# A change to a kernel

A Trainium2 kernel in raw Bass. Each change is traced through the code before it is run; then its result is given, and at the end why.

## The inputs

From the reference program:

~~~python
kernel_name = 'mk_xattn_ffn_d1_seqx_r8_3e4707'
~~~

The reference program's inputs, by name, type and shape:

~~~text
x: float32 [32, 64, 512]
ctx_4096: float32 [32, 64, 512]
pos_BxS2: int32 [32, 64]
mask_BxSxS2_ik0: int32 [32, 64, 64]
L0_xattn_Wq: float32 [512, 4096]
L0_xattn_Wk: float32 [512, 1024]
L0_xattn_Wv: float32 [512, 1024]
L0_xattn_Wo: float32 [4096, 512]
L0_ffn_weight: float32 [512, 512]
L0_ffn_bias: float32 [512]
L0_ffn_gate_w: float32 [8, 512]
L0_ffn_in_channel_scale: float32 [8, 512]
L0_ffn_out_channel_scale: float32 [8, 512]
~~~

## The kernel

This version passes the check below. Parts that the changes do not touch are left out, as marked.

~~~python
import concourse.bass as bass
from concourse import mybir
from contextlib import ExitStack
F32 = mybir.dt.float32
F32R = mybir.dt.float32r
I32 = mybir.dt.int32
ALU = mybir.AluOpType
ACT = mybir.ActivationFunctionType
AX = mybir.AxisListType
def attention_ffn(nc, x, ctx_in, pos, mask, wq, wk, wv, wo, ffn_w, ffn_bias, gate_w, in_scale, out_scale,
                  rope, out):
    B, S, E = x.shape
    D = 128
    H, KVH = wq.shape[1] // D, wk.shape[1] // D
    HG = H // KVH
    NE = gate_w.shape[0]
    MAXPOS = rope.shape[0]
    P = 128
    EC = E // P
    QT = 4
    TILES = B * S // P
    PAIRS = TILES // QT
    BT = PAIRS * P
    SLOTS = QT * KVH
    KQ = 1 + HG
    PROJ = KQ + 1
    CH = PROJ + HG
# ... lines 28 to 30 left out
    DUOS = PAIRS // 2
# ... lines 32 to 36 left out
    assert CH == 2 * RING and PROJ % WRING == 0 and BT == 512 and 2 * S == P and KVH == TJ + PAIRS + 2
    x_t = x.rearrange("(n b) s e -> n (b s) e", b=2)
# ... lines 39 to 44 left out
    stack = ExitStack()
    with stack:
        def sb(name, shape, dt=F32):
            return stack.enter_context(nc.sbuf_tensor(name, shape, dt))
        def sem(name):
            return stack.enter_context(nc.semaphore(name))
        xT_hi, xT_lo = (sb(n, [P, EC, 2 * BT], F32R) for n in ("xT_hi", "xT_lo"))
        cT_hi, cT_lo = (sb(n, [P, EC, 2 * BT], F32R) for n in ("cT_hi", "cT_lo"))
        acc = sb("acc", [P, 2 * PAIRS, E])
        cosT, sinT = sb("cosT", [P, 2 * BT]), sb("sinT", [P, 2 * BT])
        w_hi, w_lo = (sb(n, [P, WRING, EC, P], F32R) for n in ("w_hi", "w_lo"))
        wo_hi, wo_lo = (sb(n, [P, HG, E], F32R) for n in ("wo_hi", "wo_lo"))
        raw = sb("raw", [P, RING, E])
        qT = sb("qT", [P, HG // 2, 2 * BT])
        kT = sb("kT", [P, BT])
        vT = sb("vT", [P, BT])
        v_hi, v_lo = (sb(n, [P, PAIRS, D], F32R) for n in ("v_hi", "v_lo"))
        oT_hi, oT_lo = (sb(n, [P, PAIRS, HG, P], F32R) for n in ("oT_hi", "oT_lo"))
# ... lines 63 to 75 stand in the diff
        pos_one, pos_first = sb("pos_one", [P, 1], I32), sb("pos_first", [P, PAIRS], I32)
        s_stat, s_mv = sb("s_stat", [P, PAIRS, 6]), sb("s_mv", [P, PAIRS, 2])
        s_var, s_rstd = sb("s_var", [P, PAIRS]), sb("s_rstd", [P, PAIRS])
        half = sb("half", [P, PAIRS])
        x_stat, f_stat = sb("x_stat", [P, 6]), sb("f_stat", [P, 6])
        x_mv, f_mv = sb("x_mv", [P, 2]), sb("f_mv", [P, 2])
# ... lines 82 to 84 left out
        sgnT = sb("sgnT", [P, EC, E], F32R)
        in_sc, out_sc = sb("in_sc", [P, E], F32R), sb("out_sc", [P, E], F32R)
        route, routeT = sb("route", [P, P]), sb("routeT", [P, P], F32R)
        rexp = sb("rexp", [P, NE])
        rmax, rsum, rrec = sb("rmax", [P, 1]), sb("rsum", [P, 1]), sb("rrec", [P, 1])
        bias_b = sb("bias_b", [P, E])
        y = sb("y", [P, E])
        xs_hi, xs_lo = sb("xs_hi", [P, E], F32R), sb("xs_lo", [P, E], F32R)
        four_tiles = qT[:, :, :].rearrange("p a (b n) -> p (a b) n", n=E)
# ... lines 94 to 106 stand in the diff
                self.bank, self.tile, self.tile_T = bank, tile, tile_T
                self.route, self.routeT, self.rexp = route, routeT, rexp
                self.rmax, self.rsum, self.rrec = rmax, rsum, rrec
                self.xs_hi, self.xs_lo, self.y = xs_hi, xs_lo, y
        in_slot = FfnBuffers(f_stat[:, :], f_mv[:, :], f_var[:, :], f_rstd[:, :], aux[:, :], f_tile[:, :], fT[:, :], route[:, :], routeT[:, :], rexp[:, :],
                             rmax[:, :], rsum[:, :], rrec[:, :], xs_hi[:, :], xs_lo[:, :], y[:, :])
        at_end = [FfnBuffers(s_stat[:, p, :], s_mv[:, p, :], s_var[:, p:p + 1], s_rstd[:, p:p + 1],
                             [aux, sc_ps, tr_ps, o_ps[0]][p][:, :], raw[:, p, :], four_tiles[:, p, :],
                             swp[:, 0, bass.ts(p, P)], cT_hi[:, p, 0:P], rows[:, 32 * p:32 * p + NE],
                             rows[:, P + 4 * p:P + 4 * p + 1], rows[:, P + 4 * p + 1:P + 4 * p + 2],
                             rows[:, P + 4 * p + 2:P + 4 * p + 3],
                             xT_hi[:, p, E:2 * E], xT_lo[:, p, E:2 * E],
                             (cosT if p < 2 else sinT)[:, bass.ts(p % 2, E)]) for p in range(PAIRS)]
        assert QT % 2 == 0
        last_wo_hi, last_wo_lo = xT_hi[:, :, 0:E], xT_lo[:, :, 0:E]
# ... lines 122 to 124 left out
        x_in, c_in, rows_in, mask_in, res_in = (sem(n) for n in ("x_in", "c_in", "rows_in", "mask_in", "res_in"))
# ... lines 126 to 138 left out
        probs_tr, pT_h, pT_l = sem("probs_tr"), sem("pT_h"), sem("pT_l")
        pv_done, o_hi, o_lo, added, fill_ok = (sem(n) for n in ("pv_done", "o_hi", "o_lo", "added", "fill_ok"))
        pos_ok, rows_tr, rope_ok = sem("pos_ok"), sem("rows_tr"), sem("rope_ok")
        x_st1, x_st2, x_st3, x_st4, xn_ok = (sem(n) for n in ("x_st1", "x_st2", "x_st3", "x_st4", "xn_ok"))
        x_tr, x_hi, x_lo, c_tr, c_hi, c_lo = (sem(n) for n in ("x_tr", "x_hi", "x_lo", "c_tr", "c_hi", "c_lo"))
        f_st1, f_st2, f_st3, f_st4, fn_ok = (sem(n) for n in ("f_st1", "f_st2", "f_st3", "f_st4", "fn_ok"))
        fn_tr, fn_T, lg_done, rm_ok, re_ok, rr_ok = (sem(n) for n in ("fn_tr", "fn_T", "lg_done", "rm_ok", "re_ok", "rr_ok"))
        rt_ok, rt_tr, rt_hi, rt_lo = (sem(n) for n in ("rt_ok", "rt_tr", "rt_hi", "rt_lo"))
        isc_done, xs_ok, xs_h, xs_l, osc_done, osc_ok = (sem(n) for n in ("isc_done", "xs_ok", "xs_h", "xs_l", "osc_done", "osc_ok"))
        f_done, biased, y_mul, y_ok = (sem(n) for n in ("f_done", "biased", "y_mul", "y_ok"))
        LAST_STEPS, PRODUCT_STEP = 10, 6
        block = stack.enter_context(nc.Block())
        class Slot:
            def __init__(self, q, g, ffn, intake, residual=False):
                self.q, self.g = q, g
                self.U = q * KVH + g
                n = self.U if isinstance(self.U, int) else None
                self.number = n
                self.proj = n is None or n < SLOTS
                self.attn = n is None or 1 <= n <= SLOTS
                self.wo = n is None or n >= 2
                self.first_attn, self.first_proj = n == 1, n == 0
# ... lines 161 to 166 stand in the diff
                self.new_mask = isinstance(g, int) and g == 0 and (n is None or 0 < n < SLOTS)
        last_attention = Slot(QT, 0, False, False)
        def last_tile(p):
            return TILES - PAIRS + p, PAIRS + p, at_end[p]
        def run_slots(eng, slot, last_step, newest_first=False):
# ... lines 172 to 185 left out
        def quarter(eng, slot, q, has_ffn, has_intake):
            first = isinstance(q, int) and q == 0
# ... lines 188 to 195 left out
        def jobs_of(s):
            i = s.g - TJ
            t = tile_in(s, i if s.residual else s.g if isinstance(s.g, int) else s.g - PAIRS) if s.intake else None
            f = ((s.q - 1) * PAIRS + i, (1 - s.side) * PAIRS + i) if s.ffn else None
            return t, f, tile_in(s, i) if s.residual else None
        def loads_of(s):
            return FIRST_STREAM if s.first_proj else STREAM if s.proj else [PROJ + h for h in range(HG)]
        def ring_use(s, n):
            return (n % RING, n // RING + 1) if s.first_proj else ((n - HG) % RING, 2 * s.U + (n - HG) // RING + 1)
        def split_count(s, n):
            return n + 1 if s.first_proj else s.U * CH - HG + n + 1
# ... lines 207 to 210 left out
        def one(tile):
            return slice(tile, tile + 1) if isinstance(tile, int) else bass.ds(tile, 1)
        def span(start, n):
            return slice(start, start + n) if isinstance(start, int) else bass.ds(start, n)
        def row(buffer, tile):
            return buffer[:, one(tile), :].rearrange("p a n -> p (a n)")
        def row_of(dram, t):
            return dram[bass.ds(t, 1)].rearrange("a p n -> (a p) n")
        def by_chunk(bank):
            return bank[:, :].rearrange("p (c n) -> p c n", n=P)
# ... lines 221 to 227 stand in the diff
            h = j - 1
            dst = qT[:, h // 2, :].rearrange("p (b a s) -> p b a s", a=2, s=S)[:, :, h % 2, :]
            return dst, lambda ap: ap.rearrange("p (b s) -> p b s", s=S)
        def flat2(buffer):
            return buffer[:, :, :].rearrange("p b n -> p (b n)")
        def wait_alone(eng, semaphore, count):
            eng.wait_ge(semaphore, count)
# ... lines 235 to 247 stand in the diff
                    else:
                        grp = s.g
                    if not (s.first_proj and n < RING):
                        sp.wait_ge(wsplit_lo, split_count(s, n) - RING)
                    if c < PROJ:
                        src = (wk_c[:, :, bass.ts(grp, D)] if c == 0 else
                               wv_c[:, :, bass.ts(grp, D)] if c == PROJ - 1 else
                               wq_c[:, :, bass.ts(grp * HG + (c - 1), D)])
                        sp.dma_start(raw[:, r, :].rearrange("p (c n) -> p c n", n=P), src).then_inc(raw_in[r], 16)
                    else:
                        sp.dma_start(raw[:, r, :], wo[bass.ts(grp * HG + (c - PROJ), D), :]).then_inc(raw_in[r], 16)
                    if s.first_proj and n == 0:
                        for p in range(2):
                            sp.dma_start(acc[:, p, :], row_of(x_t, p)).then_inc(x_first_in[p], 16)
                if s.first_proj:
                    load_constants()
            def load_mask(q):
                for h in range(2):
                    sp.dma_start(msk[h * S:(h + 1) * S, :, :].rearrange("s n (b t) -> s n b t", b=2),
                                 mask_t[bass.ds(q * PAIRS, PAIRS)].rearrange("n s b t -> s n b t")).then_inc(mask_in, 16)
            def load_constants():
                sp.dma_start(fw, ffn_w.rearrange("(c p) n -> p c n", p=P)).then_inc(fw_in, 16)
                load_mask(0)
                sp.wait_ge(zeros_ok, 4)
                sp.dma_start(gate_raw[0:NE, :], gate_w).then_inc(gate_in, 16)
                for k in range(3):
                    sp.dma_start(in_raw[32 * k:32 * k + NE, :], in_scale).then_inc(sc_in, 16)
                    sp.dma_start(out_raw[32 * k:32 * k + NE, :], out_scale).then_inc(sc_in, 16)
# ... lines 276 to 282 stand in the diff
                    sp.wait_ge(gate_tr, 1)
                if s.new_mask:
                    sp.wait_ge(masked, s.U * DUOS)
                    load_mask(s.q)
                if s.number == SLOTS:
                    for h in range(HG):
                        r, _ = ring_use(s, h)
                        sp.wait_ge(wsplit_lo, split_count(s, h) - RING)
                        sp.dma_start(raw[:, r, :], wo[bass.ts((KVH - 1) * HG + h, D), :]).then_inc(raw_in[r], 16)
            for p in range(2):
                sp.dma_start(c_first[:, p, :], row_of(ctx_t, p)).then_inc(c_first_in[p], 16)
            run_slots(sp, slot, lambda s, step, p: None)
        @block.gpsimd
        def _(pool):
            def gather_rows(dst, positions):
                return nc.gpsimd.indirect_dma_start(dst, None, rope, bass.IndirectOffsetOnAxis(ap=positions, axis=0))
# ... lines 299 to 305 left out
            def split_lo(s, n):
                c, (r, _) = loads_of(s)[n], ring_use(s, n)
                pool.wait_ge(wsplit_hi, split_count(s, n))
                if c < PROJ:
                    hi, lo = (flat(w[:, rank(s, c) % WRING, :, :]) for w in (w_hi, w_lo))
                else:
                    hi, lo = (wo_hi, wo_lo) if s.proj else (last_wo_hi, last_wo_lo)
                    hi, lo = hi[:, c - PROJ, :], lo[:, c - PROJ, :]
                nc.gpsimd.tensor_tensor(lo, raw[:, r, :], hi.bitcast(F32), ALU.subtract).then_inc(wsplit_lo, 1)
            def rope_sum(s, j):
                pool.wait_ge(sin_done, s.U * KQ + j + 1)
                pool.wait_ge(cos_done, s.U * KQ + j + 1)
                dst, by_batch = rope_out(j)
                nc.gpsimd.tensor_tensor(dst, dst, by_batch(swp[:, j % 2, :]), ALU.add).then_inc(roped, 1)
# ... lines 320 to 331 left out
            def xs_lo_split(f, b):
                pool.wait_ge(xs_h, f + 1)
                nc.gpsimd.tensor_tensor(b.xs_lo, b.tile_T, b.xs_hi.bitcast(F32), ALU.subtract).then_inc(xs_l, 1)
            def add_residual(f, place, b):
                wait_alone(pool, y_mul, f + 1)
                nc.gpsimd.tensor_tensor(b.y, b.y, row(acc, place), ALU.add).then_inc(y_ok, 1)
            def first_projections(s):
                second = Slot(0, 1, False, False)
                for n in range(3, PROJ):
                    split_lo(s, n)
                    rope_sum(s, n - 3)
                split_lo(second, 0)
                rope_sum(s, KQ - 2)
                split_lo(second, 1)
                rope_sum(s, KQ - 1)
            def slot(s):
                t, f, residual = jobs_of(s)
                if s.first_proj:
                    return first_projections(s)
                if s.intake:
                    gather(t[0])
                    x_root(t[0])
                if s.ffn:
                    f_root(f[0], in_slot)
                if s.proj:
                    for n in range(2 if s.first_attn else 0, 3):
                        split_lo(s, n)
                if s.ffn:
                    add_bias(*f)
                if s.proj:
                    split_lo(s, 3)
                    split_lo(s, 4)
                    rope_sum(s, 0)
                    rope_sum(s, 1)
# ... lines 366 to 378 stand in the diff
                if s.number == 1:
                    pool.wait_ge(bias_in, 16)
                if s.new_mask:
                    wait_alone(pool, exped, s.U * DUOS)
                    nc.gpsimd.memset(scores[:, :, :], MASKED).then_inc(fill_ok, 1)
                if s.number == SLOTS:
                    for n in range(HG):
                        split_lo(s, n)
            def last_step(s, step, p):
                f, place, b = last_tile(p)
                if step == 0 and p == 0:
                    wait_alone(pool, roped, SLOTS * KQ)
                    nc.gpsimd.memset(swp[:, 0, :], 0.0).then_inc(route_ok, 1)
# ... lines 392 to 397 left out
                if step == 5:
                    xs_lo_split(f, b)
# ... lines 400 to 419 left out
        def _(act):
            def copy(dst, src):
                return nc.scalar.activation(dst, src, ACT.Copy)
            def scaled(dst, src):
                return nc.scalar.activation(dst, src, ACT.Copy, scale=ROOT_SCALE)
            def split_hi(s, n):
                c, (r, use) = loads_of(s)[n], ring_use(s, n)
                act.wait_ge(raw_in[r], 16 * use)
                if c < PROJ:
                    k = rank(s, c)
                    if not (s.first_proj and k < WRING):
                        act.wait_ge(proj_done, s.U * PROJ + k - WRING + 1)
                    hi = flat(w_hi[:, k % WRING, :, :])
                elif s.proj:
                    if s.wo:
                        act.wait_ge(outproj_done, (s.U - 1) * PAIRS)
                    hi = wo_hi[:, c - PROJ, :]
                else:
                    hi = last_wo_hi[:, c - PROJ, :]
                copy(hi, raw[:, r, :]).then_inc(wsplit_hi, 1)
            def v_in_rows(s):
                act.wait_ge(v_tr, s.U)
                if not s.first_attn:
                    act.wait_ge(pv_done, (s.U - 1) * DUOS)
                copy(flat2(v_hi), V_BANK[:, :]).then_inc(v_h, 1)
            def exp_duo(s, d, part=range(8)):
# ... lines 446 to 452 stand in the diff
                if 7 in part:
                    last.then_inc(exped, 1)
# ... lines 455 to 463 stand in the diff
                    act.wait_ge(outproj_done, (s.U - 2) * PAIRS + p + 1)
                copy(oT_hi[:, p, :, :].rearrange("p h (b s) -> p b h s", b=2), heads_of_o(p)).then_inc(o_hi, 1)
            def v_out(s):
                act.wait_ge(proj_done, s.U * PROJ + rank(s, PROJ - 1) + 1)
                if not s.first_proj:
                    act.wait_ge(v_tr, s.U)
                copy(vT[:, :], proj_bank(s, PROJ - 1)[:, :]).then_inc(vT_ok, 1)
            def c_split(t, place):
                act.wait_ge(c_tr, t + 1)
                copy(cT_hi[:, :, span(place * P, P)], by_chunk(aux)).then_inc(c_hi, 1)
# ... lines 474 to 477 left out
            def x_split(t, place):
                act.wait_ge(x_tr, t + 1)
                copy(xT_hi[:, :, span(place * P, P)], by_chunk(aux)).then_inc(x_hi, 1)
            def f_transposed(f, b):
                act.wait_ge(fn_tr, f + 1)
                copy(b.tile_T, b.bank).then_inc(fn_T, 1)
# ... lines 484 to 486 left out
            def route_hi(f, b):
                act.wait_ge(rt_tr, f + 1)
                copy(b.routeT, b.bank[:, 0:P]).then_inc(rt_hi, 1)
            def xs_split(f, b):
                act.wait_ge(xs_ok, f + 1)
                copy(b.xs_hi, b.tile_T).then_inc(xs_h, 1)
            def out_scales(f, b):
                act.wait_ge(osc_done, f + 1)
                if b is in_slot:
                    act.wait_ge(out_done, 16 * (f + 1))
                copy(b.y, b.bank).then_inc(osc_ok, 1)
            def store(f, b):
                act.wait_ge(y_ok, f + 1)
                nc.scalar.dma_start(row_of(out_t, f), b.y).then_inc(out_done, 16)
            def load_residual(t, place):
                nc.scalar.dma_start(row(acc, place), row_of(x_t, t)).then_inc(res_in, 16)
            def attend_last(s):
                for n in range(HG):
                    split_hi(s, n)
# ... lines 506 to 508 left out
                pT_hi_split(s, 0)
                exp_duo(s, 1, range(4, 8))
                out_hi(s, 0)
                out_hi(s, 1)
                pT_hi_split(s, 1)
            def first_attention(s):
                ffn_constants()
                split_hi(s, 2)
                v_in_rows(s)
                split_hi(s, 3)
                exp_duo(s, 0)
                split_hi(s, 4)
                split_hi(s, 5)
                exp_duo(s, 1)
                split_hi(s, 6)
# ... lines 524 to 536 stand in the diff
                split_hi(s, 4)
                act.wait_ge(fw_in, 16)
                for c in range(EC):
                    nc.scalar.activation(fw[:, c, :], fw[:, c, :], ACT.Sign).then_inc(fw_sgn, 1)
                split_hi(s, 5)
                act.wait_ge(sc_in, 16 * 6)
                copy(in_sc[:, :], in_raw[:, :]).then_inc(sc_hi, 1)
                copy(out_sc[:, :], out_raw[:, :]).then_inc(sc_hi, 1)
                second = Slot(0, 1, False, False)
                split_hi(second, 0)
                split_hi(second, 1)
            def slot(s):
                t, f, residual = jobs_of(s)
# ... lines 550 to 553 left out
                if s.first_attn:
                    return first_attention(s)
                if s.proj:
                    split_hi(s, 0)
                    split_hi(s, 1)
                if s.attn:
                    v_in_rows(s)
                if s.proj:
                    split_hi(s, 2)
                if s.intake:
                    c_split(*t)
                if s.ffn:
                    f_transposed(f[0], in_slot)
                if s.attn:
# ... lines 568 to 573 stand in the diff
                if s.ffn:
                    router_exp(f[0], in_slot)
                if s.proj:
# ... lines 577 to 601 stand in the diff
                if s.residual:
                    load_residual(*residual)
            def last_step(s, step, p):
                f, _, b = last_tile(p)
                if step == 0 and p == 1:
                    out_hi(last_attention, 2)
                    out_hi(last_attention, 3)
                piece = [None, f_transposed, router_exp, route_hi, xs_split, out_scales, None, None, None, store][step]
                if piece:
                    piece(f, b)
            def ffn_constants():
                act.wait_ge(gate_tr, 1)
                copy(gateT[:, :, :], by_chunk(GATE_BANK)[:, :, 0:NE]).then_inc(gate_ok, 1)
                for c in range(EC):
                    act.wait_ge(fw_tr, c + 1)
                    copy(sgnT[:, c, :], SGN_BANK[c][:, :]).then_inc(fw_ok, 1)
            def first_quarter():
                for p in range(PAIRS):
                    act.wait_ge(c_tr, p + 1)
                    copy(cT_hi[:, :, bass.ts(p, P)], by_chunk(C_BANK[p])).then_inc(c_hi, 1)
                    if p == 1:
                        split_hi(first_slot, 0)
                split_hi(first_slot, 1)
                split_hi(first_slot, 2)
                for p in range(PAIRS):
                    act.wait_ge(x_tr, p + 1)
                    copy(xT_hi[:, :, bass.ts(p, P)], by_chunk(X_BANK[p])).then_inc(x_hi, 1)
                for i in range(PAIRS // 2):
                    act.wait_ge(rows_tr, 2 * i + 2)
                    scaled(cosT[:, bass.ts(i, 2 * P)], ROWS_BANK[i][:, 0:2 * P])
                    scaled(sinT[:, bass.ts(i, 2 * P)], ROWS_BANK[i][:, 2 * P:4 * P]).then_inc(rope_ok, 2)
            nc.scalar.dma_start(pos_i[:, :], pos.rearrange("(n b) s -> (b s) n", b=2),
                                allow_slow_non_contiguous=True).then_inc(pos_in, 16)
            for p in (2, 3):
                nc.scalar.dma_start(c_first[:, p, :], row_of(ctx_t, p)).then_inc(c_first_in[p], 16)
            for p in (2, 3):
                nc.scalar.dma_start(acc[:, p, :], row_of(x_t, p)).then_inc(x_first_in[p], 16)
# ... lines 639 to 644 left out
        def _(dve):
            def lo_of(dst, src, hi):
                return nc.vector.tensor_tensor(dst, src, hi.bitcast(F32), ALU.subtract)
# ... lines 648 to 651 left out
            def soft_a(s, d):
                n = (s.U - 1) * DUOS + d
                if d == 0 and isinstance(s.g, int) and s.g == 1:
# ... lines 655 to 658 left out
                nc.vector.copy_predicated(
                    sc.rearrange("p i (a n) -> p i a n", a=2),
                    msk[:, 2 * d:2 * d + 2, :].unsqueeze(2).to_broadcast([P, 2, 2, P]),
                    DUO_BANK[d][:, :].rearrange("p (i a n) -> p i a n", i=2, a=2)).then_inc(masked, 1)
                dve.wait_ge(masked, n + 1)
                nc.vector.tensor_reduce(neg_max[:, d, :], sc.rearrange("p i (a t) -> p (i a) t", t=S),
                                        AX.X, ALU.max, negate=True).then_inc(maxed, 1)
            def soft_b(s, d):
                n = (s.U - 1) * DUOS + d
                e = probs[:, d, :].rearrange("p (k t) -> p k t", t=S)
                dve.wait_ge(exped, n + 1)
                nc.vector.reciprocal(srec[:, d, :], ssum[:, d, :]).then_inc(recd, 1)
                dve.wait_ge(recd, n + 1)
                nc.vector.tensor_tensor(e, e, srec[:, d, :].unsqueeze(2).to_broadcast([P, 8, S]),
                                        ALU.mult).then_inc(probs_ok, 1)
            def v_lo_split(s):
                dve.wait_ge(v_h, s.U)
# ... lines 676 to 682 stand in the diff
                      oT_hi[:, p, :, :].rearrange("p h (b s) -> p b h s", b=2)).then_inc(o_lo, 1)
            def rotate(s, j):
                k = j % 2
                here = span(s.side * BT, BT)
                dst, by_batch = rope_out(j)
                if s.attn and j == 0:
                    dve.wait_ge(scores_done, s.U * DUOS)
                bank = proj_bank(s, j)
                dve.wait_ge(proj_done, s.U * PROJ + rank(s, j) + 1)
                if s.first_proj:
                    dve.wait_ge(rope_ok, PAIRS)
                if j >= 2:
                    dve.wait_ge(roped, s.U * KQ + j - 1)
                elif not s.first_proj:
                    dve.wait_ge(roped, s.U * KQ - j)
                for to, of in ((slice(0, D // 2), slice(D // 2, D)), (slice(D // 2, D), slice(0, D // 2))):
                    last = nc.vector.tensor_tensor(swp[to, k, :], bank[of, :], sinT[to, here], ALU.mult)
                last.then_inc(sin_done, 1)
                nc.vector.tensor_tensor(dst, by_batch(bank[:, :]), by_batch(cosT[:, here]), ALU.mult).then_inc(cos_done, 1)
# ... lines 702 to 710 left out
            def x_stats(t):
                dve.wait_ge(x_in, 16 * (t - PAIRS + 1))
                tile_stats(x_tile[:, :], x_stat[:, :], x_mv[:, :], x_var[:, :], x_st1, x_st2, x_st3, t)
            def x_norm(t):
                dve.wait_ge(x_st4, t + 1)
                nc.vector.tensor_scalar(x_tile[:, :], x_tile[:, :], x_mv[:, 0:1], x_rstd[:, :],
                                        ALU.subtract, ALU.mult).then_inc(xn_ok, 1)
            def c_lo_split(t, place):
                dve.wait_ge(c_hi, t + 1)
                lo_of(cT_lo[:, :, span(place * P, P)], by_chunk(aux), cT_hi[:, :, span(place * P, P)]).then_inc(c_lo, 1)
            def x_lo_split(t, place):
                dve.wait_ge(x_hi, t + 1)
                lo_of(xT_lo[:, :, span(place * P, P)], by_chunk(aux), xT_hi[:, :, span(place * P, P)]).then_inc(x_lo, 1)
# ... lines 724 to 729 left out
            def router_max(f, b):
                dve.wait_ge(lg_done, f + 1)
                nc.vector.tensor_reduce(b.rmax, b.bank[:, 0:NE], AX.X, ALU.max, negate=True).then_inc(rm_ok, 1)
# ... lines 733 to 739 left out
            def route_lo(f, b):
                dve.wait_ge(rt_hi, f + 1)
                lo_of(b.routeT[64:96, :], b.bank[64:96, 0:P], b.routeT[64:96, :]).then_inc(rt_lo, 1)
            def scale_in(f, b):
                dve.wait_ge(isc_done, f + 1)
                nc.vector.tensor_tensor(b.tile_T, b.bank, b.tile_T, ALU.mult).then_inc(xs_ok, 1)
            def finish(f, b):
                dve.wait_ge(f_done, f + 1)
                dve.wait_ge(osc_ok, f + 1)
                nc.vector.tensor_tensor(b.y, b.bank, b.y, ALU.mult).then_inc(y_mul, 1)
            def attend_last(s):
# ... lines 751 to 757 left out
                pT_lo_split(s, 0)
# ... lines 759 to 762 left out
                pT_lo_split(s, 1)
            def first_attention(s):
                v_lo_split(s)
                soft_a(s, 0)
                soft_a(s, 1)
                rotate(s, 0)
                rotate(s, 1)
                soft_b(s, 0)
# ... lines 771 to 778 stand in the diff
                out_lo(s, 2)
                out_lo(s, 3)
            def slot(s):
                t, f, residual = jobs_of(s)
                if s.number == SLOTS:
                    return attend_last(s)
                if s.first_attn:
                    return first_attention(s)
                if s.intake:
                    pick_positions(t[0])
                    x_stats(t[0])
                if s.ffn:
                    dve.wait_ge(added, s.q * KVH * PAIRS)
                    f_stats(*f, in_slot)
                    f_norm(*f, in_slot)
                if s.wo:
                    add_out(s, 0)
                if s.attn:
# ... lines 797 to 799 left out
                if s.intake:
# ... lines 801 to 803 left out
                    add_out(s, 1)
                if s.attn:
                    soft_b(s, 0)
                if s.wo:
                    add_out(s, 2)
# ... lines 809 to 846 stand in the diff
                    wait_alone(dve, res_in, 16 * PAIRS * s.q)
            def last_step(s, step, p):
                f, place, b = last_tile(p)
                if step == 0:
                    add_out(s, p)
# ... lines 852 to 858 left out
                if step == 2:
                    router_max(f, b)
# ... lines 861 to 863 left out
                if step == 4:
                    scale_in(f, b)
# ... lines 866 to 878 left out
            def first_quarter():
# ... lines 880 to 883 left out
                for p in range(PAIRS):
                    dve.wait_ge(c_hi, p + 1)
                    here = bass.ts(p, P)
                    lo_of(cT_lo[:, :, here], by_chunk(C_BANK[p]), cT_hi[:, :, here]).then_inc(c_lo, 1)
# ... lines 888 to 897 left out
                for p in range(PAIRS):
                    nc.vector.tensor_scalar(x_first[p][:, :], acc[:, p, :], s_mv[:, p, 0:1], s_rstd[:, p:p + 1],
                                            ALU.subtract, ALU.mult).then_inc(xn_ok, 1)
                for p in range(PAIRS):
                    dve.wait_ge(x_hi, p + 1)
                    here = bass.ts(p, P)
                    lo_of(xT_lo[:, :, here], by_chunk(X_BANK[p]), xT_hi[:, :, here]).then_inc(x_lo, 1)
            def scales_lo():
                dve.wait_ge(sc_hi, 2)
                lo_of(in_sc[32:64, :], in_raw[32:64, :], in_sc[32:64, :]).then_inc(sc_lo, 1)
                lo_of(out_sc[32:64, :], out_raw[32:64, :], out_sc[32:64, :]).then_inc(sc_lo, 1)
# ... lines 909 to 911 left out
        def _(pe):
            def transpose(dst, src):
                return nc.tensor.transpose(dst, src, ident[:, :])
            def transpose_tile(bank, src):
                for c in range(EC):
                    last = transpose(bank[:, bass.ts(c, P)], src[:, bass.ts(c, P)])
                return last
            def split_products(bank, operands):
                last, n = None, len(operands)
                for i, (a_hi, a_lo, b_hi, b_lo) in enumerate(operands):
                    nc.tensor.matmul(bank, a_hi, b_hi, start=i == 0, stop=False)
                    nc.tensor.matmul(bank, a_hi, b_lo, start=False, stop=False)
                    last = nc.tensor.matmul(bank, a_lo, b_hi, start=False, stop=i == n - 1)
                return last
            def out_proj(s, p):
# ... lines 927 to 939 left out
                pe.wait_ge(o_lo, n + 1)
                hi, lo = (last_wo_hi, last_wo_lo) if s.after_last else (wo_hi, wo_lo)
                split_products(chunk[OUT_BANK[p]][:, :],
                               [(oT_hi[:, p, h, :], oT_lo[:, p, h, :], hi[:, h, :], lo[:, h, :])
                                for h in range(HG)]).then_inc(outproj_done, 1)
            def v_rows(s):
                pe.wait_ge(vT_ok, s.U)
                if not s.first_attn:
                    pe.wait_ge(o_lo, (s.U - 1) * PAIRS)
                for p in range(PAIRS):
                    last = transpose(V_BANK[:, bass.ts(p, D)], vT[:, bass.ts(p, P)])
                last.then_inc(v_tr, 1)
            def scores_of(s, d):
                n = (s.U - 1) * DUOS + d
                pe.wait_ge(roped, s.U * KQ)
                if not s.first_attn:
                    pe.wait_ge(pT_l, n - DUOS + 1)
                for p in (2 * d, 2 * d + 1):
                    for hp in range(HG // 2):
                        for b in range(2):
                            at, place = 2 * p + b, 4 * (p % 2) + 2 * hp + b
                            for a in range(2):
                                queries = slice(at * P + a * S, at * P + (a + 1) * S)
                                last = nc.tensor.matmul(DUO_BANK[d][a * S:(a + 1) * S, bass.ts(place, S)],
                                                        qT[:, hp, queries], kT[:, bass.ts(at, S)], start=True, stop=True)
                last.then_inc(scores_done, 1)
            def probs_T(s, d):
                n = (s.U - 1) * DUOS + d
                pe.wait_ge(probs_ok, n + 1)
                for k in range(4):
                    last = transpose(DUO_BANK[d][:, bass.ts(k, P)], probs[:, d, bass.ts(k, P)])
                last.then_inc(probs_tr, 1)
            def values(s, d):
                n = (s.U - 1) * DUOS + d
                pe.wait_ge(pT_l, n + 1)
                if d == 0:
# ... lines 976 to 988 stand in the diff
                if s.first_proj:
                    if j < 2:
                        pe.wait_ge(c_lo if j == 0 else x_lo, PAIRS)
                    elif j == 2:
                        pe.wait_ge(vT_ok, 1)
# ... lines 994 to 1012 left out
            def t_context(t):
                pe.wait_ge(c_in, 16 * (t - PAIRS + 1))
                transpose_tile(aux, c_tile).then_inc(c_tr, 1)
# ... lines 1016 to 1019 left out
            def t_x(t):
                pe.wait_ge(c_lo, t + 1)
                pe.wait_ge(xn_ok, t + 1)
                transpose_tile(aux, x_tile).then_inc(x_tr, 1)
            def t_f(f, b):
                pe.wait_ge(fn_ok, f + 1)
                transpose_tile(b.bank, b.tile).then_inc(fn_tr, 1)
            def t_logits(f, b):
                pe.wait_ge(fn_T, f + 1)
                for c in range(EC):
                    last = nc.tensor.matmul(b.bank[:, 0:NE], b.tile_T[:, bass.ts(c, P)], gateT[:, c, :],
                                            start=c == 0, stop=c == EC - 1)
                last.then_inc(lg_done, 1)
# ... lines 1033 to 1035 left out
            def t_in_scales(f, b):
                pe.wait_ge(rt_lo, f + 1)
                for c in range(EC):
                    last = nc.tensor.matmul(b.bank[:, bass.ts(c, P)], in_sc[:, bass.ts(c, P)], b.routeT,
                                            start=True, stop=True)
                last.then_inc(isc_done, 1)
# ... lines 1042 to 1044 left out
            def t_product(f, b):
                pe.wait_ge(osc_ok, f + 1)
                pe.wait_ge(xs_l, f + 1)
                for c in range(EC):
                    nc.tensor.matmul(b.bank, b.xs_hi[:, bass.ts(c, P)], sgnT[:, c, :], start=c == 0, stop=False)
                    last = nc.tensor.matmul(b.bank, b.xs_lo[:, bass.ts(c, P)], sgnT[:, c, :],
                                            start=False, stop=c == EC - 1)
                last.then_inc(f_done, 1)
            def attend_last(s):
# ... lines 1054 to 1061 left out
                values(s, 0)
# ... lines 1063 to 1067 left out
            def first_attention(s):
# ... lines 1069 to 1072 left out
                scores_of(s, 0)
                scores_of(s, 1)
                project(s, 1)
                project(s, 2)
                project(s, 3)
                probs_T(s, 0)
# ... lines 1079 to 1087 stand in the diff
                if s.first_proj:
                    return first_projections(s)
                if s.first_attn:
                    return first_attention(s)
                t, f = (job and job[0] for job in jobs_of(s)[:2])
                if s.wo:
                    out_proj(s, 0)
                if s.attn:
                    v_rows(s)
                    scores_of(s, 0)
                    scores_of(s, 1)
                if s.intake:
                    t_context(t)
                if s.ffn:
                    t_f(f, in_slot)
                if s.wo:
                    out_proj(s, 1)
                    out_proj(s, 2)
                    out_proj(s, 3)
                if s.proj:
                    project(s, 0)
                if s.attn:
                    probs_T(s, 0)
                    probs_T(s, 1)
                if s.intake:
                    t_rows(t)
                    t_x(t)
                if s.ffn:
                    t_logits(f, in_slot)
                if s.proj:
# ... lines 1118 to 1123 stand in the diff
                    project(s, 2)
                if s.ffn:
# ... lines 1126 to 1133 stand in the diff
                    project(s, 4)
                if s.ffn:
                    t_product(f, in_slot)
                if s.proj:
                    project(s, 5)
            def last_step(s, step, p):
                f, _, b = last_tile(p)
                if step == 0:
                    if p == 1:
                        values(last_attention, 1)
# ... lines 1144 to 1146 left out
            def idle_products(count):
                for n in range(count):
                    nc.tensor.matmul(chunk[0][:, bass.ts(n % EC, P)], ident[:, :], ident[:, :], start=True, stop=True)
            def first_quarter():
# ... lines 1151 to 1158 left out
                for p in range(PAIRS):
                    pe.wait_ge(xn_ok, p + 1)
                    transpose_tile(X_BANK[p], x_first[p]).then_inc(x_tr, 1)
                pe.wait_ge(rows_first_in, 16 * PAIRS)
                for p in range(PAIRS):
                    bank, i = ROWS_BANK[p // 2], p % 2
                    transpose(bank[:, bass.ts(i, P)], rows_first[:, p, 0:P])
                    transpose(bank[:, bass.ts(2 + i, P)], rows_first[:, p, P:2 * P]).then_inc(rows_tr, 1)
            def ffn_constants():
# ... lines 1168 to 1172 left out
                for c in range(EC):
                    for o in range(EC):
                        last = transpose(SGN_BANK[c][:, bass.ts(o, P)], fw[:, o, bass.ts(c, P)])
                    last.then_inc(fw_tr, 1)
# ... lines 1177 to 1199 left out
~~~

## The check

Each version is built for the chip and then run in the instruction-level simulator with its race detector on. The run must end, and the outputs must be finite and agree with the reference within bounds. A version can fail by a data race, a semaphore race, a deadlock, NaN or inf, wrong values, a read of memory that it has not written, or a refusal by the build. The simulator fills memory that was never written with NaN and refuses most reads of bytes that still belong to an earlier tile.

## Change 1, to the kernel above

~~~diff
--- before.py
+++ after.py
@@ -63,13 +63,14 @@
         scores = sb("scores", [P, PAIRS, 2 * P])
         msk = sb("msk", [P, PAIRS, P], I32)
         probs = sb("probs", [P, DUOS, 8 * S])
-        pT_hi, pT_lo = (sb(n, [P, 2, 2 * P], F32R) for n in ("pT_hi", "pT_lo"))
+        pT_hi, pT_lo = (sb(n, [P, DUOS, 2, 2 * P], F32R) for n in ("pT_hi", "pT_lo"))
         swp = sb("swp", [P, 2, BT])
         ident = sb("ident", [P, P])
         neg_max = sb("neg_max", [P, DUOS, 8])
         ssum = sb("ssum", [P, DUOS, 8])
         srec = sb("srec", [P, DUOS, 8])
-        c_tile, x_tile, f_tile, fT = (sb(n, [P, E]) for n in ("c_tile", "x_tile", "f_tile", "fT"))
+        x_tile, c_tile = sb("x_tile", [P, E]), sb("c_tile", [P, E])
+        f_tile, fT = x_tile, c_tile
         rows = sb("rows", [P, 2 * P])
         pos_i = sb("pos_i", [P, TILES], I32)
         pos_f, pos_w = sb("pos_f", [P, TILES]), sb("pos_w", [P, TILES])
@@ -94,13 +95,15 @@
         fw, c_first, rows_first = acc[:, PAIRS:2 * PAIRS, :], four_tiles, scores
         in_raw, out_raw, gate_raw = probs[:, 0, :], probs[:, 1, :], c_tile
         chunk = [stack.enter_context(nc.psum_tensor(f"chunk{i}", [P, 512], F32)) for i in range(3)]
-        sc_ps, tr_ps, aux = (stack.enter_context(nc.psum_tensor(n, [P, 512], F32)) for n in ("sc_ps", "tr_ps", "aux"))
-        o_both = stack.enter_context(nc.psum_tensor("o_ps", [P, 2, 512], F32))
+        aux = stack.enter_context(nc.psum_tensor("aux", [P, 512], F32))
+        duo_both, o_both = (stack.enter_context(nc.psum_tensor(n, [P, 2, 512], F32)) for n in ("duo_ps", "o_ps"))
         o_ps = [o_both[:, i, :] for i in range(2)]
+        sc_ps, tr_ps = (duo_both[:, i, :] for i in range(2))
         DUO_BANK, V_BANK, TABLE_BANK = [sc_ps, tr_ps], o_ps[0], o_ps[1]
+        OUTPUTS = [o_both, duo_both]
         C_BANK, X_BANK = [aux, sc_ps, tr_ps, o_ps[0]], [chunk[2], o_ps[1], sc_ps, aux]
         ROWS_BANK, SGN_BANK, GATE_BANK = [tr_ps, o_ps[0]], [o_ps[0], sc_ps, tr_ps, aux], o_ps[1]
-        x_first = [x_tile, f_tile, fT, y]
+        x_first = [x_tile[:, :], swp[:, 0, :], swp[:, 1, :], y[:, :]]
         class FfnBuffers:
             def __init__(self, stat, mv, var, rstd, bank, tile, tile_T, route, routeT, rexp, rmax, rsum, rrec, xs_hi, xs_lo, y):
                 self.stat, self.mv, self.var, self.rstd = stat, mv, var, rstd
@@ -161,6 +164,7 @@
                 self.first_wo = n == 2
                 self.after_last = n == SLOTS + 1
                 self.ffn, self.intake, self.residual = ffn, intake, residual
+                self.past_ffn = intake and not residual and not isinstance(g, int)
                 side = q % 2
                 self.side = side
                 self.wo_side = side if not isinstance(g, int) or g >= 2 else 1 - side
@@ -221,7 +225,7 @@
         def flat(ap):
             return ap.rearrange("p c n -> p (c n)")
         def heads_of_o(p):
-            return o_both[:, :, bass.ts(p % 2, HG * S)].rearrange("p b (h s) -> p b h s", h=HG)
+            return OUTPUTS[p // 2][:, :, bass.ts(p % 2, HG * S)].rearrange("p b (h s) -> p b h s", h=HG)
         def rope_out(j):
             if j == 0:
                 return kT[:, :], lambda ap: ap
@@ -235,13 +239,20 @@
             eng.sem_inc(waits_passed, 1)
         @block.sync
         def _(sp):
-            def load_tile(t):
+            def load_x(s, t):
+                sp.wait_ge(x_tr, t)
+                if s.past_ffn:
+                    sp.wait_ge(fn_tr, s.q * PAIRS)
+                sp.dma_start(x_tile[:, :], row_of(x_t, t)).then_inc(x_in, 16)
+            def load_c(s, t):
                 sp.wait_ge(c_tr, t)
+                if s.past_ffn:
+                    sp.wait_ge(xs_l, s.q * PAIRS)
                 sp.dma_start(c_tile[:, :], row_of(ctx_t, t)).then_inc(c_in, 16)
-                sp.wait_ge(x_tr, t)
-                sp.dma_start(x_tile[:, :], row_of(x_t, t)).then_inc(x_in, 16)
             def load_weights(s):
                 for n, c in enumerate(loads_of(s)):
+                    if s.intake and n == 2:
+                        load_c(s, jobs_of(s)[0][0])
                     r, _ = ring_use(s, n)
                     if c >= PROJ:
                         grp = (s.g + KVH - 1) % KVH if isinstance(s.g, int) else s.g - 1
@@ -276,7 +287,7 @@
                 sp.dma_start(bias_b[:, :], ffn_bias.rearrange("(a n) -> a n", a=1).to_broadcast([P, E])).then_inc(bias_in, 16)
             def slot(s):
                 if s.intake:
-                    load_tile(jobs_of(s)[0][0])
+                    load_x(s, jobs_of(s)[0][0])
                 if s.proj:
                     load_weights(s)
                 if s.number == 1:
@@ -366,13 +377,13 @@
                     split_lo(s, 5)
                     split_lo(s, 6)
                     split_lo(s, 7)
+                if s.ffn:
+                    xs_lo_split(f[0], in_slot)
+                if s.proj:
                     rope_sum(s, 2)
-                if s.ffn:
-                    xs_lo_split(f[0], in_slot)
-                if s.proj:
-                    rope_sum(s, 3)
                     split_lo(s, 8)
                     split_lo(s, 9)
+                    rope_sum(s, 3)
                     rope_sum(s, 4)
                 if s.ffn:
                     add_residual(*f, in_slot)
@@ -446,7 +457,7 @@
                 n = (s.U - 1) * DUOS + d
                 act.wait_ge(maxed, n + 1)
                 if not s.first_attn:
-                    act.wait_ge(probs_tr, n - 1)
+                    act.wait_ge(probs_tr, n - DUOS + 1)
                 for k in part:
                     last = nc.scalar.activation(probs[:, d, bass.ts(k, S)], scores[:, 2 * d + k // 4, bass.ts(k % 4, S)], ACT.Exp,
                                                 bias=neg_max[:, d, k:k + 1], accum_out=ssum[:, d, k:k + 1])
@@ -455,9 +466,9 @@
             def pT_hi_split(s, d):
                 n = (s.U - 1) * DUOS + d
                 act.wait_ge(probs_tr, n + 1)
-                if not (s.first_attn and d == 0):
-                    act.wait_ge(pv_done, n)
-                copy(flat2(pT_hi), DUO_BANK[d][:, :]).then_inc(pT_h, 1)
+                if not s.first_attn:
+                    act.wait_ge(pv_done, n - DUOS + 1)
+                copy(flat(pT_hi[:, d, :, :]), DUO_BANK[d][:, :]).then_inc(pT_h, 1)
             def out_hi(s, p):
                 act.wait_ge(pv_done, (s.U - 1) * DUOS + p // 2 + 1)
                 if not s.first_attn:
@@ -524,13 +535,11 @@
                 split_hi(s, 7)
                 pT_hi_split(s, 0)
                 pT_hi_split(s, 1)
-                out_hi(s, 0)
-                out_hi(s, 1)
                 split_hi(s, 8)
                 split_hi(s, 9)
+                for p in range(PAIRS):
+                    out_hi(s, p)
                 v_out(s)
-                out_hi(s, 2)
-                out_hi(s, 3)
             def first_projections(s):
                 split_hi(s, 3)
                 v_out(s)
@@ -568,6 +577,7 @@
                     exp_duo(s, 0)
                     exp_duo(s, 1)
                     pT_hi_split(s, 0)
+                    pT_hi_split(s, 1)
                 if s.intake:
                     rope_tables(*t)
                     x_split(*t)
@@ -577,25 +587,26 @@
                     split_hi(s, 3)
                     split_hi(s, 4)
                 if s.attn:
-                    pT_hi_split(s, 1)
                     out_hi(s, 0)
                     out_hi(s, 1)
                 if s.ffn:
                     route_hi(f[0], in_slot)
                 if s.proj:
                     split_hi(s, 5)
-                    split_hi(s, 6)
-                    split_hi(s, 7)
-                if s.ffn:
-                    xs_split(f[0], in_slot)
                 if s.attn:
                     out_hi(s, 2)
                     out_hi(s, 3)
-                if s.ffn:
-                    out_scales(f[0], in_slot)
+                if s.proj:
+                    split_hi(s, 6)
+                    split_hi(s, 7)
+                if s.ffn:
+                    xs_split(f[0], in_slot)
                 if s.proj:
                     split_hi(s, 8)
                     split_hi(s, 9)
+                if s.ffn:
+                    out_scales(f[0], in_slot)
+                if s.proj:
                     v_out(s)
                 if s.ffn:
                     store(f[0], in_slot)
@@ -676,7 +687,7 @@
                 lo_of(flat2(v_lo), V_BANK[:, :], flat2(v_hi)).then_inc(v_ok, 1)
             def pT_lo_split(s, d):
                 dve.wait_ge(pT_h, (s.U - 1) * DUOS + d + 1)
-                lo_of(flat2(pT_lo), DUO_BANK[d][:, :], flat2(pT_hi)).then_inc(pT_l, 1)
+                lo_of(flat(pT_lo[:, d, :, :]), DUO_BANK[d][:, :], flat(pT_hi[:, d, :, :])).then_inc(pT_l, 1)
             def out_lo(s, p):
                 dve.wait_ge(o_hi, (s.U - 1) * PAIRS + p // 2 * 2 + 2)
                 lo_of(oT_lo[:, p, :, :].rearrange("p h (b s) -> p b h s", b=2), heads_of_o(p),
@@ -771,8 +782,8 @@
                 soft_b(s, 1)
                 rotate(s, 2)
                 pT_lo_split(s, 0)
+                pT_lo_split(s, 1)
                 rotate(s, 3)
-                pT_lo_split(s, 1)
                 out_lo(s, 0)
                 out_lo(s, 1)
                 rotate(s, 4)
@@ -809,38 +820,36 @@
                     add_out(s, 3)
                 if s.attn:
                     soft_b(s, 1)
-                if s.proj:
-                    rotate(s, 0)
-                if s.ffn:
-                    router_max(f[0], in_slot)
                 if s.attn:
                     pT_lo_split(s, 0)
+                    pT_lo_split(s, 1)
+                if s.ffn:
+                    router_max(f[0], in_slot)
+                if s.proj:
+                    rotate(s, 0)
                 if s.intake:
                     x_lo_split(*t)
                 if s.ffn:
                     routing(f[0], in_slot)
                 if s.proj:
                     rotate(s, 1)
-                if s.attn:
-                    pT_lo_split(s, 1)
                 if s.ffn:
                     route_lo(f[0], in_slot)
                 if s.attn:
                     out_lo(s, 0)
                     out_lo(s, 1)
+                if s.ffn:
+                    scale_in(f[0], in_slot)
                 if s.proj:
                     rotate(s, 2)
-                if s.ffn:
-                    scale_in(f[0], in_slot)
-                if s.proj:
                     rotate(s, 3)
                 if s.attn:
                     out_lo(s, 2)
                     out_lo(s, 3)
+                if s.proj:
+                    rotate(s, 4)
                 if s.ffn:
                     finish(f[0], in_slot)
-                if s.proj:
-                    rotate(s, 4)
                 if s.first_proj:
                     scales_lo()
                 if isinstance(s.g, int) and s.g == 1 and s.proj and s.number != 1:
@@ -976,13 +985,11 @@
                     pe.wait_ge(v_ok, s.U)
                     if s.intake:
                         pe.wait_ge(rope_ok, jobs_of(s)[0][0] + 1)
-                else:
-                    pe.wait_ge(o_lo, 2 * n)
                 for i in range(2):
                     for k, (v, probs_of) in enumerate(((v_hi, pT_hi), (v_hi, pT_lo), (v_lo, pT_hi))):
                         for b in range(2):
                             keys = slice(b * S, (b + 1) * S)
-                            last = nc.tensor.matmul(o_both[:, b, bass.ts(i, HG * S)], v[keys, 2 * d + i, :], probs_of[keys, i, :],
+                            last = nc.tensor.matmul(OUTPUTS[d][:, b, bass.ts(i, HG * S)], v[keys, 2 * d + i, :], probs_of[keys, d, i, :],
                                                     start=k == 0, stop=k == 2)
                 last.then_inc(pv_done, 1)
             def project(s, j):
@@ -1079,9 +1086,9 @@
                 probs_T(s, 1)
                 project(s, 4)
                 values(s, 0)
+                values(s, 1)
                 project(s, 5)
                 pe.wait_ge(sc_lo, 2)
-                values(s, 1)
             def slot(s):
                 if s.number == SLOTS:
                     return attend_last(s)
@@ -1118,6 +1125,7 @@
                     project(s, 1)
                 if s.attn:
                     values(s, 0)
+                    values(s, 1)
                 if s.ffn:
                     t_route(f, in_slot)
                 if s.proj:
@@ -1126,8 +1134,6 @@
                     t_in_scales(f, in_slot)
                 if s.proj:
                     project(s, 3)
-                if s.attn:
-                    values(s, 1)
                 if s.ffn:
                     t_out_scales(f, in_slot)
                 if s.proj:
~~~

### Trace

1. The hunks in order.
 - `pT_hi, pT_lo` grow to `[P, DUOS, 2, 2 * P]`. `f_tile, fT = x_tile, c_tile` become aliases.
 - PSUM: `sc_ps, tr_ps` become the halves of `duo_both`. `OUTPUTS = [o_both, duo_both]`. `x_first` uses `swp[:, 0/1, :]`.
 - `past_ffn` is a new flag, and `heads_of_o` indexes `OUTPUTS[p // 2]`.
 - sync: `load_x` and `load_c`, with waits on `fn_tr` and `xs_l`. `load_c` moves to n == 2 of the weight loads.
 - gpsimd: `xs_lo_split` moves before `rope_sum(s, 2)`, and `rope_sum(s, 3)` after the splits 8 and 9.
 - scalar: `exp_duo` and `pT_hi_split` waits are rewritten, and the order in `first_attention` and `slot` changes.
 - vector: `pT_lo_split` indices and the slot order change.
 - tensor: the `o_lo` wait in `values` goes, the output is `OUTPUTS[d]`, and `values(s, 1)` follows `values(s, 0)`.

2. Space. pT adds 2 × 2 KiB per partition (DUOS = 2), and removing `f_tile` and `fT` frees 2 × 2 KiB, since E = 512. The net is zero. PSUM stays at 3 chunks + aux + 2 + 2 = 8 banks. `sc_ps, tr_ps` are now APs; `[aux, sc_ps, tr_ps, o_ps[0]][p][:, :]` and `sc_ps[:, bass.ts(..)]` slice an AP, as the `o_ps` entries already did.

3. Shapes. `flat(pT_hi[:, d, :, :])` is "p c n -> p (c n)", 2 × 256 = 512 columns, matching `DUO_BANK[d][:, :]`. `probs_of[keys, d, i, :]` is [64, 256]. The output `OUTPUTS[d][:, b, bass.ts(i, HG * S)]` is 256 columns of bank b. Legal.

4. Does values(s, 0) write `o_both` before its readers finish? Bank `o_ps[0]` is also V_BANK. In slot U, `v_rows` waits `o_lo >= (U-1)*PAIRS`, so all of slot U-1's `o_both` and `duo_both` readers are done; `values(s, 0)` still waits `v_ok, s.U`, so V_BANK has been read. `o_ps[1]` is TABLE_BANK, covered by the `rope_ok` wait. This closes.

5. Does values(s, 1) write `duo_both` while `pT` splits read it? It writes both halves, sc_ps and tr_ps. It waits `pT_l >= n + 1` with n = (U-1)*2 + 1, i.e. 2U. `pT_l` counts on the vector queue in the order d = 0, 1, so both lo splits have read both banks, and each followed its hi split through `pT_h`. The PE order probs_T(0), probs_T(1), values(0), values(1) precedes. This closes.

6. Does scores_of(U+1) overwrite `duo_both` before out_hi/out_lo(2, 3) read it? Its wait `pT_l, n - DUOS + 1` is no cover for output. But `v_rows(s)` comes before `scores_of` on PE and waits `o_lo >= (U-1)*PAIRS` for the new U, thus four increments per earlier slot. `out_lo` waits `o_hi` at `p // 2 * 2 + 2`, so ACT is also done. In attend_last the leading PE lines are left out.

7. The last slot. `attend_last` on PE calls `values(s, 0)`, and `values(last_attention, 1)` comes in `last_step` at step 0, p == 1. That now writes sc_ps and tr_ps. at_end banks are `[aux, sc_ps, tr_ps, o_ps[0]]`: p = 1 uses sc_ps, p = 2 tr_ps and p = 3 o_ps[0]. Formerly values(.,1) wrote o_both with an `o_lo` wait. Does a `t_f` on sc_ps at a later step overlap out_lo(2, 3)? `fn_ok` for f at p = 1 follows `f_stats` on the vector queue, after `add_out(s, p)`, which waits out_proj. out_proj(1) waits o_lo only up to its own n + 1, tile 1. Tile stats for p = 1 need only added tile 1. So t_f(p = 1) could write sc_ps (transpose) while out_hi(2), out_hi(3) on ACT or out_lo(2), out_lo(3) on DVE still read the same bank.

8. Test this against the order. ACT: `step == 0 and p == 1` issues out_hi(2), out_hi(3); then ACT pieces follow. DVE: `last_step` step 0 begins `add_out(s, p)`; lines 852 to 858 are left out and probably hold the out_lo(2, 3) of last_attention. `newest_first` and the step-to-p order in run_slots (172 to 185) are also hidden. If out_lo(2, 3) is issued at step 0, p = 1 on DVE after `add_out`, then whether f_norm for p = 1 follows it on the same queue decides. `fn_ok` from the normalisation needs `f_st4` from gpsimd's root, a later DVE instruction; with it at step 0 after or step 1, out_lo(2, 3) come first in the queue. The Trainium skill says VectorE's queue is strict FIFO, but completion visibility goes by semaphores; the increment on a later DVE instruction covers the earlier ones on that queue. out_lo waits for o_hi, so ACT is ordered as well. The printed lines neither break nor prove it. PE out_proj(2), (3) need o_lo of those tiles, and PE runs in order.

9. Does values(last, 1) itself meet an earlier user of sc_ps or tr_ps? At step 0, p = 1, only p = 0 work (aux) may have started. pT_l = 2*SLOTS is awaited. The two pT readers on DVE in attend_last are `pT_lo_split(s, 0)` and `(s, 1)`. On ACT, out_hi(0), out_hi(1) come before pT_hi_split(1), whose printed new wait is `pv_done, n - DUOS + 1`. No cycle: out_hi(0) needs pv_done of d = 0, and values(0) needs pT_l only 2*SLOTS - 1. Fine.

10. Aliases of x_tile: intake slots g = TJ..; `jobs_of` gives intake t = g - PAIRS for non-residual loops, and KVH = TJ + PAIRS + 2. In an FFN slot, f_norm writes x_tile. FFN and intake in one slot would clash in x_tile. The vector order with both would be x_stats, f_stats, f_norm, with x_stats and f_norm on one tile. `past_ffn = intake and not residual and not isinstance(g, int)` suggests residual loads go with the FFN, and plain intake follows at g >= TJ + PAIRS or precedes. `tile_in(s, i if s.residual else ... s.g - PAIRS)`: for symbolic g without residual, index g - PAIRS; for int g, index g. So int-g slots (g = 0..TJ-1) carry tiles 0..TJ-1, FFN slots g = TJ..TJ+PAIRS-1 carry f and residuals, and symbolic slots g >= TJ + PAIRS carry tiles g - PAIRS >= TJ. KVH - TJ - PAIRS = 2 such slots, so TJ + 2 = PAIRS and TJ = 2, KVH = 8. In residual slots, intake with `i` would load x_tile for tile i too if s.intake were true; but then past_ffn would not exclude it. The flag `intake` for FFN slots sits in lines 188 to 195, left out.

11. Does f_norm of quarter q overwrite x_tile in use? The last intake before the FFN slots is g = 1; x_tile is read by PE t_x. f_norm's writer on DVE follows x_lo_split, which waits `x_hi`, which waits `x_tr`: ordered. c_tile as fT: ACT `f_transposed` writes c_tile after its earlier x_split/c_split, which awaited `c_tr`. Ordered.

12. Is the reload ordered after the FFN? `load_x` for symbolic g waits `fn_tr, s.q * PAIRS`. Quarter q's FFN slots treat f = (q-1)*PAIRS + i, so after them fn_tr = q*PAIRS: exact for q >= 1, and 0 for q = 0. f_tile's readers are PE's transposes; fn_tr covers these. `load_c` waits `xs_l = q*PAIRS`; readers of fT are t_logits, scale_in, xs_split and xs_lo_split, and xs_l is the last. Covered. Next quarter's g = 0, 1 follow x_tr and c_tr counts.

13. Start: `gate_raw = c_tile`, read by gate_tr; sync waits `gate_tr, 1` in slot 1 before load_c of slot 1, or slot 0? If slot.number 1 had intake, load_c would run inside load_weights, before `if s.number == 1`. But `slot` on the vector and scalar engines returns `first_attention` early with no intake for slot 1, and PE likewise, so slots 0 and 1 carry none. `x_first` in swp: PE transposes it, then `rotate` of slot 0 writes swp after DVE's own waits on `x_hi`, which ACT raises after `x_tr`. Ordered.

14. Deadlock check in a slot. ACT: exp(0, 1), pT_hi(0, 1), rope/x_split, splits 3, 4, out_hi(0, 1), route_hi, split 5, out_hi(2, 3), splits 6, 7, xs_split, 8, 9, out_scales, v_out. DVE: soft_b(0, 1), pT_lo(0, 1), router_max, rotate 0, x_lo, routing, rotate 1, route_lo, out_lo(0, 1), scale_in, rotate 2, 3, out_lo(2, 3), rotate 4, finish. rotate 2 needs roped of 0 and project(2); project(2) needs weights split 4 or so, done. rotate 3 needs roped 2 (`j - 1`): pool's rope_sum(0), (1) come early. rotate 3 awaits roped >= base + 2: done. rotate 4 awaits base + 3, rope_sum(2), after xs_lo_split, which needs xs_split on ACT, which needs scale_in, before rotate 2. No cycle. Pool splits 8 and 9 need ACT 8 and 9, after xs_split. `router_exp` sits before splits 3, 4 on ACT and needs router_max, before rotate 0. t_logits precedes project(1) on PE, needing only f_transposed. No cycle seen.

15. sync: `load_c` at n = 2 waits c_tr of the previous tile, and splits 0, 1 on ACT precede c_split. Pool splits 0 to 2 come before add_bias. t_context on PE waits c_in, before project(0); weight loads n = 0, 1 wait wsplit_lo of earlier slots, no dependence on this slot's PE. Closed.

16. Weighing: the steady state closes on `pe.wait_ge(o_lo, (s.U - 1) * PAIRS)` in `v_rows`. The riskiest access is `values(last_attention, 1)` into sc_ps and tr_ps beside the closing FFN tiles (steps 7 and 8), whose order rests partly on left-out lines. No printed line fails, so a pass is the forecast, with a race at the tail as the main alternative.

Verdict before the run: it passes the check (chance of passing: 66 in 100).

### Result

The version failed with a data race.

~~~text
PsumBankConflict: PSUM bank conflict (core 0): PE WRITE(aux) and the earlier DVE READ(aux) both use PSUM bank 3, partitions 0-31, and nothing orders them: the earlier instruction is DVE instruction #562 and engine PE is only synchronized with DVE instructions through #561.
Prior Instruction I-4457 : DVE TensorTensor wait:S[osc_ok]>=R[DVE_tmp_4286] out=[dt.float32@y_set:[[512, 128], [1, 512]]] in=[dt.float32@aux_set:[[512, 128], [1, 512]], dt.float32@y_set:[[512, 128], [1, 512]]] op=AluOpType.mult  update:S[y_mul]++1
Current Instruction I-7198 :  PE Matmult wait:S[c_in]>=R[PE_tmp_7195] out=[dt.float32@aux_set:[[512, 128], [1, 128]]] in=[dt.float32@ident_set:[[128, 128], [1, 128]], dt.float32@c_tile_set:[[512, 128], [1, 128]]] start_tensor_calc=True stop_tensor_calc=True is_transpose=True tile_size=(128, 128) tile_position=(0, 0) 
~~~

## Trying a fix

The transposing PE write I-7198, waiting on `c_in` with `c_tile` as input, is `t_context`; the earlier read of `aux`, I-4457, DVE #562, is the multiply in `finish`. PE is synchronized with DVE only through #561. Before the change `finish` preceded `rotate(s, 4)`, so the wait in the next slot's `scores_of`, `roped >= s.U * KQ`, reached through `rope_sum(s, 4)` a DVE instruction later than `finish`, before `t_context`. The change puts `finish` after `rotate(s, 4)`; that wait now stops just short of it. `load_c` waits for `c_tr` and `xs_l`, neither covering `y_mul`. A repair must order `finish` before `t_context`. A PE wait on `y_mul` would do; restoring this one order needs no new count. `t_f` is already covered by `fn_ok`.

~~~diff
--- before.py
+++ after.py
@@ -847,8 +847,8 @@
                     out_lo(s, 2)
                     out_lo(s, 3)
+                if s.ffn:
+                    finish(f[0], in_slot)
                 if s.proj:
                     rotate(s, 4)
-                if s.ffn:
-                    finish(f[0], in_slot)
                 if s.first_proj:
                     scales_lo()
~~~

`roped` from `rope_sum(s, 4)` again comes after `finish`, so `scores_of` orders the next `t_context` behind the read of `aux`. `finish` needs `f_done` and `osc_ok`; `t_product`, `out_scales` and splits 8 and 9 need no result of `rotate(s, 4)`, so no cycle appears. Counts and space stay the same. The remaining risk is a second fault at the tail, where `values(last_attention, 1)` writes `sc_ps` and `tr_ps` beside partly unprinted closing steps. Chance of passing: 77 in 100.

The patched version passed the check.

The run confirms that restoring one order suffices in the simulator; the patched version was not run on a chip. The patch cures the fault by taking back one swap of the change. It gives up letting `rotate(s, 4)` run ahead of `finish`: the rotation, and through `roped` the next slot's `scores_of`, again stand behind `f_done` and `osc_ok`. The forecast that no cycle appears rested partly on left-out lines, in `project` and `t_out_scales`; the run ended, which bears it out. The closing tiles passed too; no run tested them alone.

## Why change 1 failed

The rule comes from the message and from the Trainium skill's PSUM page, which agree that a TensorE write and a VectorE read of one bank and quadrant must be ordered; the page adds that a colliding read mostly returns wrong data. Before the change the protection was indirect: a wait met by a later instruction of an in-order queue also covered the read in front of it. Nothing in the failing version orders the pair, so the two may collide on a chip too; it was not run there.

The trace in hindsight. Step 14 listed the new vector order "rotate 4, finish" and tested it only for a cycle. It never asked which wait elsewhere had relied on `finish` coming first. Step 1 had already left the swap out, writing only "the slot order change".

Step 12 checked the first intake after the FFN for `x_tile` and `c_tile` but not for `aux`, which `t_context` overwrites. Step 15 then closed "t_context on PE waits c_in" as a deadlock matter. Setting the read of `b.bank` beside `transpose_tile(aux, c_tile)` would have raised the question of order.

Step 16's "the steady state closes" on the `o_lo` wait was therefore false: that wait covers attention outputs, not the FFN's bank. Its "No printed line fails" was false too, since both accesses to `aux` and the swap are printed. The tail race suspected in steps 7 and 8 was not the failure; the patched version keeps that code and passes the check, which settles nothing about a chip.

To carry over. When two instructions on one queue swap places, find every wait on the other engines that is met through the one formerly later, and check whether it was also the only order covering the one formerly earlier. Do this for each buffer and each PSUM bank that the earlier one reads or writes, not only for the buffers whose names changed.
